# A change to a kernel

A Trainium2 kernel in raw Bass. Each change is traced through the code before it is run; then its result is given, and at the end why.

## The inputs

The reference program's inputs, by name, type and shape:

~~~text
x: float32 [64, 64, 256]
cond_256: float32 [64, 64]
cond_64: float32 [64, 64]
mask_SxS_bk1: bool [64, 64]
L0_cond_input_basis: float32 [64, 256]
L0_cond_mode_to_rank: float32 [64, 64]
L0_cond_output_basis: float32 [64, 256]
L0_ffn_router_w: float32 [256, 8]
L0_ffn_router_b: float32 [8]
L0_ffn_W1: float32 [8, 256, 128]
L0_ffn_b1: float32 [8, 128]
L0_ffn_W2: float32 [8, 128, 256]
L0_ffn_b2: float32 [8, 256]
L1_cond_Wq: float32 [256, 256]
L1_cond_Wk: float32 [256, 256]
L1_cond_Wv: float32 [256, 256]
L1_cond_Wo: float32 [256, 256]
L1_cond_rms_scale: float32 [256]
L1_cond_Wc: float32 [512, 64]
L1_cond_bc: float32 [512]
L1_ffn_clip_x: float32 [1]
L1_ffn_clip_down: float32 [1]
L1_ffn_w_gate: float32 [704, 256]
L1_ffn_w_up: float32 [704, 256]
L1_ffn_w_down: float32 [256, 704]
~~~

## The kernel

This version passes the check below. Parts that the changes do not touch are left out, as marked.

~~~python
from contextlib import ExitStack
import concourse.bass as bass
from concourse import mybir
F32 = mybir.dt.float32
F32R = mybir.dt.float32r
BF16 = mybir.dt.bfloat16
U8 = mybir.dt.uint8
ALU = mybir.AluOpType
ACT = mybir.ActivationFunctionType
AX_X = mybir.AxisListType.X
RMAX = bass.bass_isa.ReduceOp.max
RADD = bass.bass_isa.ReduceOp.add
P = 128
D = 256
KT = D // P
BATCH = 64
SEQ = 64
TOK = BATCH * SEQ
CH = 512
CHUNKS = TOK // CH
CB = CH // SEQ
TILES = CH // P
R = 64
NE = 8
HEADS = 16
DH = D // HEADS
HH = HEADS // KT
HP = HH // 2
PAIRS = BATCH // 2
FF = 704
MT = -(-FF // P)
TAIL = FF - (MT - 1) * P
EPS_GRAM = 1e-4
EPS_RMS = 1e-6
SCALE = DH ** -0.5
QMAX = 127.0
MAGIC = 12582912.0
MASKED = -2.0 ** 127
class Order:
    def __init__(self, engine, sem, base=0):
        self.engine, self.sem, self.base, self.n = engine, sem, base, 0
    def add(self, instruction):
        self.n += 1
        instruction.then_inc(self.sem, 1)
        return self.n
    def wait(self, n=None):
        self.engine.wait_ge(self.sem, self.base + (self.n if n is None else n))
    def link(self, instruction):
        self.add(instruction)
        self.wait()
def need(engine, sem, value):
    if not isinstance(value, int) or value > 0:
        engine.wait_ge(sem, value)
def bcast_mid(ap, n):
    return ap.unsqueeze(1).to_broadcast([ap.shape[0], n, ap.shape[1]])
def bcast_last(ap, n):
    return ap.unsqueeze(2).to_broadcast([ap.shape[0], ap.shape[1], n])
class Memory:
    def __init__(self, nc, scope, prefix):
        self.nc, self.scope, self.prefix = nc, scope, prefix
    def sb(self, name, shape, dt=F32):
        return self.scope.enter_context(self.nc.sbuf_tensor(self.prefix + name, shape, dt))
    def banks(self, n):
        return [self.scope.enter_context(self.nc.psum_tensor(f"{self.prefix}bank{i}", [P, CH], F32)) for i in range(n)]
    def sem(self, name):
        return self.scope.enter_context(self.nc.semaphore(self.prefix + name))
def prepare(nc, w, io):
    with ExitStack() as scope:
# ... lines 69 to 114 left out
        with nc.Block() as block:
            @block.sync
            def _(sp):
                sp.dma_start(raw[:, :], io["raw"]).then_inc(ld_chol, 16)
                sp.dma_start(ident[:, :], io["ident"]).then_inc(ld_chol, 16)
                sp.dma_start(w["below"][:, :], io["below"]).then_inc(ld_chol, 16)
                sp.dma_start(raw_t[:, :], io["raw_t"]).then_inc(ld_raw_t, 16)
                for i in range(2):
                    half = slice(i * R, (i + 1) * R)
                    sp.dma_start(ib_t[:, :, i, :], io["ib_t"]).then_inc(ld_proj, 16)
                    sp.dma_start(w["spec"][half, :], io["cond_t"]).then_inc(ld_proj, 16)
                for c in range(CHUNKS):
                    sp.dma_start(w["x"][:, :, c * CH:(c + 1) * CH], io["x"][c]).then_inc(ld_x[c], 16)
                sp.dma_start(w2_raw, io["w2"]).then_inc(ld_split, 16)
                for i, name in enumerate(("wq", "wk", "wv")):
                    sp.dma_start(qkv_raw[:, i, :, :], io[name]).then_inc(ld_split, 16)
                sp.dma_start(w["wo"][:, :, :], io["wo"]).then_inc(ld_late, 16)
                sp.wait_ge(ld_late, 16)
            @block.gpsimd
            def _(pool):
                nc.gpsimd.memset(b2_pad[:, :], 0.0).then_inc(b2_set, 1)
                nc.gpsimd.memset(w["rb"][:, :], 0.0).then_inc(pads_set, 1)
                nc.gpsimd.memset(rw[:, :, :], 0.0).then_inc(pads_set, 1)
                nc.gpsimd.memset(rows_gu[:, MT - 1, :], 1.0).then_inc(pads_set, 1)
                nc.gpsimd.memset(rows_gu[:, 2 * MT - 1, :], 1.0).then_inc(pads_set, 1)
                nc.gpsimd.memset(int_d[:, :, FF:MT * P], 0.0).then_inc(pads_set, 1)
                nc.gpsimd.memset(w["magic"][:, :], MAGIC).then_inc(pads_set, 1)
                nc.gpsimd.memset(w["mask_pad"][:, :, :, :], 0.0).then_inc(pads_set, 1)
                pool.wait_ge(b2_set, 1)
                for g in range(4):
                    pool.dma_start(b2_pad[32 * g:32 * g + NE, :], io["b2"]).then_inc(ld_b2, 16)
                pool.wait_ge(split_high, 1)
                nc.gpsimd.tensor_tensor(w["w2_low"][:, :, :], w2_raw, w["w2_high"][:, :, :].bitcast(F32),
                                        ALU.subtract).then_inc(split_low, 1)
                for i, name in enumerate(("wq", "wk", "wv")):
                    pool.wait_ge(split_high, 2 + i)
                    nc.gpsimd.tensor_tensor(w[name][:, 1, :, :], qkv_raw[:, i, :, :], w[name][:, 0, :, :].bitcast(F32),
                                            ALU.subtract).then_inc(split_low, 1)
# ... lines 153 to 223 left out
            def _(pe):
# ... lines 225 to 249 left out
                def turn(i):
                    pe.wait_ge(ints_ready, 1 if i < 3 else 2)
                    if i >= 2:
                        pe.wait_ge(turned_used, i - 1)
# ... lines 254 to 263 left out
                pe.wait_ge(ld_chol, 16 * 3)
                nc.tensor.matmul(bank[0][0:R, 0:R], raw[:, :], raw[:, :], start=True, stop=True).then_inc(gram_ready, 1)
                for j in range(R):
                    pe.wait_ge(row_used, j + 1)
                    nc.tensor.matmul(bank[0][0:R, 0:R + 1], ident[0:R, j:j + 1].to_broadcast([R, R]),
                                     elim[:, j:j + R + 1], start=True, stop=True).then_inc(row_ready, 1)
                    if j % 8 == 0:
                        project(j // 8)
# ... lines 272 to 279 left out
                pe.wait_ge(m_copied, 2)
                nc.tensor.matmul(bank[1][0:R, 0:R], inv_t[:, :], raw_t[:, :], start=True, stop=True).then_inc(q_ready, 1)
                pe.wait_ge(q_signed, 1)
                nc.tensor.transpose(bank[2][:, 0:R], q_t[:, :, :].rearrange("p a r -> p (a r)"),
# ... lines 284 to 406 left out
def route(nc, w):
    with ExitStack() as scope:
# ... lines 409 to 420 left out
        with nc.Block() as block:
            @block.tensor
            def _(pe):
                def hidden(c, first):
                    if not first:
                        pe.wait_ge(hid_scaled, c)
                    rhs = w["hid"][:, bass.ds(c * CH, CH)]
                    nc.tensor.matmul(bank[0][:, :], w["mix_high"][:, :], rhs, start=True, stop=False)
                    nc.tensor.matmul(bank[0][:, :], w["mix_low"][:, :], rhs, start=False, stop=True).then_inc(hid_ready, 1)
                def logit(c, first):
                    pe.wait_ge(hid_low, c + 1)
                    if not first:
                        pe.wait_ge(logit_copied, c)
                    rhs = w["hid"][:, bass.ds(c * CH, CH)]
                    nc.tensor.matmul(bank[1][:, :], w["rw_high"][:, :], rhs, start=True, stop=False)
                    nc.tensor.matmul(bank[1][:, :], w["rw_low"][:, :], rhs, start=False, stop=True).then_inc(logit_ready, 1)
                def turn(c, first):
                    pe.wait_ge(logit_copied, c + 1)
                    if not first:
                        pe.wait_ge(turned_used, c)
                    for t in range(TILES):
                        last = nc.tensor.transpose(bank[2][:, t * P:(t + 1) * P], logit_t[:, t * P:(t + 1) * P],
                                                   w["ident"][:, :])
                    last.then_inc(turned, 1)
                hidden(0, True)
                hidden(1, False)
                logit(0, True)
                turn(0, True)
                with pe.Fori(2, CHUNKS) as c:
                    hidden(c, False)
                    logit(c - 1, False)
                    turn(c - 1, False)
                logit(CHUNKS - 1, False)
                turn(CHUNKS - 1, False)
            @block.scalar
            def _(act):
                def high(c):
                    act.wait_ge(hid_scaled, c + 1)
                    nc.scalar.activation(w["hid"][:, bass.ds(c * CH, CH)], hid32[:, :], ACT.Copy).then_inc(hid_high, 1)
                def logit(c, first):
                    act.wait_ge(logit_ready, c + 1)
                    if not first:
                        act.wait_ge(turned, c)
                    nc.scalar.activation(logit_t[:, :], bank[1][:, :], ACT.Identity, bias=w["rb"][:, 0:1]).then_inc(logit_copied, 1)
                high(0)
                high(1)
                logit(0, True)
                with act.Fori(2, CHUNKS) as c:
                    high(c)
                    logit(c - 1, False)
                logit(CHUNKS - 1, False)
                act.wait_ge(gap_ready, 1)
                nc.scalar.activation(wt2[:, :], top[:, :], ACT.Exp).then_inc(exp_ready, 1)
            @block.vector
            def _(v):
                def scale(c, first):
                    v.wait_ge(hid_ready, c + 1)
                    if not first:
                        v.wait_ge(hid_low, c)
                    nc.vector.tensor_tensor(hid32[:, :].rearrange("p (b t) -> p b t", t=SEQ),
                                            bank[0][:, :].rearrange("p (b t) -> p b t", t=SEQ),
                                            bcast_last(w["rank"][:, bass.ds(c * CB, CB)], SEQ), ALU.mult).then_inc(hid_scaled, 1)
                    v.wait_ge(hid_high, c + 1)
                    part = w["hid"][R:P, bass.ds(c * CH, CH)]
                    nc.vector.tensor_tensor(part, hid32[R:P, :], part.bitcast(F32), ALU.subtract).then_inc(hid_low, 1)
                def gather(c):
                    v.wait_ge(turned, c + 1)
                    nc.vector.tensor_copy(logits[:, bass.ds(c * TILES, TILES), :],
                                          bank[2][:, :].rearrange("p (t n) -> p t n", n=P)[:, :, 0:NE]).then_inc(turned_used, 1)
                scale(0, True)
                scale(1, False)
                gather(0)
                with v.Fori(2, CHUNKS) as c:
                    scale(c, False)
                    gather(c - 1)
                gather(CHUNKS - 1)
                me = Order(v, dve)
                v.wait_ge(turned_used, CHUNKS)
                prio = bcast_mid(w["prio"][:, :], n_t)
                def best(values, maximum, pick):
                    me.link(nc.vector.tensor_reduce(maximum[:, :], values[:, :, :], AX_X, ALU.max))
                    me.link(nc.vector.tensor_tensor(a[:, :, :], values[:, :, :], bcast_last(maximum[:, :], NE), ALU.is_equal))
                    me.link(nc.vector.tensor_tensor(a[:, :, :], a[:, :, :], prio, ALU.mult))
                    me.link(nc.vector.tensor_reduce(top[:, :], a[:, :, :], AX_X, ALU.max))
                    me.link(nc.vector.tensor_tensor(pick[:, :, :], a[:, :, :], bcast_last(top[:, :], NE), ALU.is_equal))
                best(logits, max1, pick1)
                me.link(nc.vector.scalar_tensor_tensor(b[:, :, :], pick1[:, :, :], -3.0e38, logits[:, :, :], ALU.mult, ALU.add))
                best(b, max2, pick2)
                me.link(nc.vector.tensor_tensor(top[:, :], max2[:, :], max1[:, :], ALU.subtract))
                nc.vector.sem_inc(gap_ready, 1)
                v.wait_ge(exp_ready, 1)
                me.link(nc.vector.tensor_scalar(wt1[:, :], wt2[:, :], 1.0, None, ALU.add))
                me.link(nc.vector.reciprocal(wt1[:, :], wt1[:, :]))
                me.link(nc.vector.tensor_tensor(wt2[:, :], wt2[:, :], wt1[:, :], ALU.mult))
                me.link(nc.vector.tensor_tensor(pick1[:, :, :], pick1[:, :, :], bcast_last(wt1[:, :], NE), ALU.mult))
                me.link(nc.vector.tensor_tensor(pick2[:, :, :], pick2[:, :, :], bcast_last(wt2[:, :], NE), ALU.mult))
                me.link(nc.vector.tensor_tensor(a[:, :, :], pick1[:, :, :], pick2[:, :, :], ALU.add))
                me.link(nc.vector.tensor_copy(w["gate_high"][:, :, :], a[:, :, :]))
                me.link(nc.vector.tensor_tensor(w["gate_low"][:, :, :], a[:, :, :], w["gate_high"][:, :, :].bitcast(F32), ALU.subtract))
def experts(nc, w):
    with ExitStack() as scope:
        s = Memory(nc, scope, "moe_")
        bank = s.banks(8)
        out_bank, h1_bank, gate_bank, qkv_bank = bank[0:2], bank[2:4], bank[4:6], bank[6:8]
        gate_t = s.sb("gate_t", [P, CH], F32R)
        act_h = s.sb("act_h", [P, 2, CH])
        high, low = s.sb("high", [P, 2, CH], F32R), s.sb("low", [P, 2, CH], F32R)
        x2_high, x2_low = s.sb("x2_high", [P, KT, CH], F32R), s.sb("x2_low", [P, KT, CH], F32R)
        names = ("mask_ready", "mask_turned", "gate_copied", "h1_ready", "act_ready", "gate_ready", "gated_ready",
                 "high_ready", "low_ready", "gated_used", "out_ready", "x2_ready", "x2_high_ready", "x2_low_ready",
                 "qkv_ready", "qk_copied", "v_copied")
        (mask_ready, mask_turned, gate_copied, h1_ready, act_ready, gate_ready, gated_ready,
         high_ready, low_ready, gated_used, out_ready, x2_ready, x2_high_ready, x2_low_ready,
         qkv_ready, qk_copied, v_copied) = (s.sem(n) for n in names)
        big = w["big"]
        q_all = big[:, 0:KT * TOK].rearrange("p (t k n) -> p t k n", t=PAIRS, k=KT)
        k_all = big[:, KT * TOK:2 * KT * TOK].rearrange("p (t k n) -> p t k n", t=PAIRS, k=KT)
        v_all = big[:, 2 * KT * TOK:3 * KT * TOK].rearrange("p (t b h d) -> p t b h d", t=PAIRS, b=2, d=DH)
        AHEAD = 3
        VG = 2
        def chunks(engine, body):
            body(0, True, True)
            with engine.Fori(1, CHUNKS - 1) as c:
                body(c, False, True)
            body(CHUNKS - 1, False, False)
        def ahead(c, n, more, do):
            if n + AHEAD < NE:
                do(c, n + AHEAD)
            elif more:
                do(c + 1, n + AHEAD - NE)
        with nc.Block() as block:
            @block.tensor
            def _(pe):
                def mask_turn(c):
                    pe.wait_ge(mask_ready, c + 1)
                    need(pe, qk_copied, (c - 2) * 4 + 3)
                    for t in range(TILES):
                        last = nc.tensor.transpose(qkv_bank[0][:, t * P:(t + 1) * P],
                                                   w["mask_pad"][:, t, :, :].rearrange("p g n -> p (g n)"), w["ident"][:, :])
                    last.then_inc(mask_turned, 1)
                def first_layer(c, n):
                    need(pe, act_ready, c * NE + n - 1)
                    rhs = w["hid"][:, bass.ds(c * CH, CH)]
                    nc.tensor.matmul(h1_bank[n % 2][:, :], w["w1_high"][:, n * P:(n + 1) * P], rhs, start=True, stop=False)
                    nc.tensor.matmul(h1_bank[n % 2][:, :], w["w1_low"][:, n * P:(n + 1) * P], rhs,
                                     start=False, stop=True).then_inc(h1_ready, 1)
                    if n == 0:
                        pe.wait_ge(gate_copied, c + 1)
                    need(pe, gated_ready, c * NE + n - 1)
                    nc.tensor.matmul(gate_bank[n % 2][:, :], w["select"][:, n:n + 1].to_broadcast([P, P]), gate_t[:, :],
                                     start=True, stop=True).then_inc(gate_ready, 1)
                def bias(c):
                    for f in range(KT):
                        need(pe, x2_ready, (c - 1) * KT + f + 1)
                        nc.tensor.matmul(out_bank[f][:, :], w["b2_high"][:, f * P:(f + 1) * P], gate_t[:, :],
                                         start=True, stop=False, skip_group_check=True)
                def second_layer(c, n):
                    pe.wait_ge(low_ready, c * NE + n + 1)
                    for f in range(KT):
                        cols = slice(f * P, (f + 1) * P)
                        for weight, rows in ((w["w2_high"], high), (w["w2_high"], low), (w["w2_low"], high)):
                            last = nc.tensor.matmul(out_bank[f][:, :], weight[:, n, cols], rows[:, n % 2, :], start=False,
                                                    stop=n == NE - 1 and weight is w["w2_low"], skip_group_check=True)
                        if n == NE - 1:
                            last.then_inc(out_ready, 1)
                    nc.tensor.sem_inc(gated_used, 1) if n == NE - 1 else last.then_inc(gated_used, 1)
                def qkv(c, i):
                    if i == 0:
                        pe.wait_ge(x2_low_ready, c * KT + KT)
                        if not isinstance(c, int) or c < CHUNKS - 1:
                            pe.wait_ge(gate_copied, c + 2)
                    if i == 1:
                        need(pe, qk_copied, c * 4)
                    if 2 <= i < 4:
                        pe.wait_ge(v_copied, c * 2 + i - 1)
                    if i >= 4:
                        pe.wait_ge(qk_copied, c * 4 + i - 3)
                    passes = ((0, x2_high), (0, x2_low), (1, x2_high))
                    if i < VG:
                        for t in range(2):
                            at = (2 * i + t) * P
                            for k in range(KT):
                                for part, x2 in passes:
                                    last = nc.tensor.matmul(qkv_bank[i % 2][:, t * D:(t + 1) * D], x2[:, k, at:at + P],
                                                            w["wv"][:, part, k, :], start=k == 0 and x2 is x2_high and part == 0,
                                                            stop=k == KT - 1 and part == 1)
                    else:
                        weight = (w["wq"], w["wk"])[(i - VG) // 2]
                        for k in range(KT):
                            for part, x2 in passes:
                                last = nc.tensor.matmul(qkv_bank[i % 2][:, :], weight[:, part, k, (i % 2) * P:(i % 2 + 1) * P],
                                                        x2[:, k, :], start=k == 0 and x2 is x2_high and part == 0,
                                                        stop=k == KT - 1 and part == 1)
                    last.then_inc(qkv_ready, 1)
                def body(c, first, more):
                    bias(c)
                    for n in range(NE):
                        second_layer(c, n)
                        if n == 5 and more:
                            mask_turn(c + 1)
                        if n < 6 and not first:
                            qkv(c - 1, n)
                        ahead(c, n, more, first_layer)
                mask_turn(0)
                for n in range(AHEAD):
                    first_layer(0, n)
                chunks(pe, body)
                for i in range(6):
                    qkv(CHUNKS - 1, i)
            @block.scalar
            def _(act):
                def gates(c):
                    act.wait_ge(mask_turned, c + 1)
                    need(act, gate_ready, c * NE)
                    nc.scalar.activation(gate_t[:, :], qkv_bank[0][:, :], ACT.Copy).then_inc(gate_copied, 1)
                def high_part(c, n):
                    act.wait_ge(gated_ready, c * NE + n + 1)
                    need(act, gated_used, c * NE + n - 1)
                    nc.scalar.activation(high[:, n % 2, :], act_h[:, n % 2, :], ACT.Copy).then_inc(high_ready, 1)
                def gelu(c, n):
                    act.wait_ge(h1_ready, c * NE + n + 1)
                    need(act, low_ready, c * NE + n - 1)
                    nc.scalar.activation(act_h[:, n % 2, :], h1_bank[n % 2][:, :], ACT.Gelu,
                                         bias=w["b1"][:, n:n + 1]).then_inc(act_ready, 1)
                    if n > 0:
                        high_part(c, n - 1)
                    elif not isinstance(c, int) or c > 0:
                        high_part(c - 1, NE - 1)
                def x2_part(c):
                    for f in range(KT):
                        act.wait_ge(x2_ready, c * KT + f + 1)
                        need(act, qkv_ready, c * 6)
                        nc.scalar.activation(x2_high[:, f, :], w["x"][:, f, bass.ds(c * CH, CH)],
                                             ACT.Copy).then_inc(x2_high_ready, 1)
                def copy(c, i):
                    act.wait_ge(qkv_ready, c * 6 + i + 1)
                    dst = (q_all, k_all)[(i - VG) // 2][:, bass.ds(c * TILES, TILES), i % 2, :]
                    nc.scalar.activation(dst, qkv_bank[i % 2][:, :].rearrange("p (t n) -> p t n", n=P),
                                         ACT.Copy).then_inc(qk_copied, 1)
                def body(c, first, more):
                    for n in range(NE):
                        if n == 5 and more:
                            gates(c + 1)
                        if VG <= n < 6 and not first:
                            copy(c - 1, n)
                        ahead(c, n, more, gelu)
                        if n + AHEAD == NE and not more:
                            high_part(c, NE - 1)
                    x2_part(c)
                gates(0)
                for n in range(AHEAD):
                    gelu(0, n)
                chunks(act, body)
                for i in range(VG, 6):
                    copy(CHUNKS - 1, i)
            @block.vector
            def _(v):
                def low_part(c, n):
                    v.wait_ge(high_ready, c * NE + n + 1)
                    need(v, gated_used, c * NE + n - 1)
                    nc.vector.tensor_tensor(low[:, n % 2, :], act_h[:, n % 2, :], high[:, n % 2, :].bitcast(F32),
                                            ALU.subtract).then_inc(low_ready, 1)
                def weigh(c, n):
                    v.wait_ge(act_ready, c * NE + n + 1)
                    v.wait_ge(gate_ready, c * NE + n + 1)
                    nc.vector.tensor_tensor(act_h[:, n % 2, :], act_h[:, n % 2, :], gate_bank[n % 2][:, :],
                                            ALU.mult).then_inc(gated_ready, 1)
                    if n > 0:
                        low_part(c, n - 1)
                    elif not isinstance(c, int) or c > 0:
                        low_part(c - 1, NE - 1)
                def add(c):
                    for f in range(KT):
                        v.wait_ge(out_ready, c * KT + f + 1)
                        x = w["x"][:, f, bass.ds(c * CH, CH)]
                        nc.vector.tensor_tensor(x, out_bank[f][:, :], x, ALU.add).then_inc(x2_ready, 1)
                def x2_part(c):
                    for f in range(KT):
                        v.wait_ge(x2_high_ready, c * KT + f + 1)
                        v.wait_ge(x2_ready, c * KT + f + 1)
                        nc.vector.tensor_tensor(x2_low[:, f, :], w["x"][:, f, bass.ds(c * CH, CH)],
                                                x2_high[:, f, :].bitcast(F32), ALU.subtract).then_inc(x2_low_ready, 1)
                def copy(c, i):
                    v.wait_ge(qkv_ready, c * 6 + i + 1)
                    src = qkv_bank[i % 2][:, :].rearrange("p (t h j d) -> p t h j d", t=2, j=2, d=DH)
                    for b in range(2):
                        for j in range(2):
                            dst = v_all[j * SEQ:(j + 1) * SEQ, bass.ds(c * TILES + 2 * i, 2), b, :, :]
                            last = nc.vector.tensor_copy(dst, src[b * SEQ:(b + 1) * SEQ, :, :, j, :])
                    last.then_inc(v_copied, 1)
                def body(c, first, more):
                    for n in range(NE):
                        if n < VG and not first:
                            copy(c - 1, n)
                        if n == NE - 1:
                            add(c)
                        ahead(c, n, more, weigh)
                        if n + AHEAD == NE and not more:
                            low_part(c, NE - 1)
                    x2_part(c)
                for n in range(AHEAD):
                    weigh(0, n)
                chunks(v, body)
                for i in range(VG):
                    copy(CHUNKS - 1, i)
            @block.gpsimd
            def _(pool):
                def masks(c):
                    need(pool, mask_turned, c)
                    for part, g in ((w["gate_high"], 0), (w["gate_low"], 2)):
                        src = part[:, bass.ds(c * TILES, TILES), :].bitcast(F32)
                        for i in range(2):
                            last = nc.gpsimd.tensor_copy(w["mask_pad"][:, :, g + i, 0:NE], src)
                    last.then_inc(mask_ready, 1)
                masks(0)
                with pool.Fori(1, CHUNKS) as c:
                    masks(c)
def attention(nc, w):
    with ExitStack() as scope:
        s = Memory(nc, scope, "att_")
        bank = s.banks(8)
        score_bank, prob_bank, val_bank, proj_bank = bank[0:2], bank[2:4], bank[4:6], bank[6]
        q_s = s.sb("q_s", [P, KT, P])
# ... lines 744 to 753 left out
        names = ("q_copied", "k_ready_v", "k_ready_g", "v_copied", "v_cleared", "score_ready", "max_ready", "shift_ready",
                 "exp_ready", "sum_ready", "inv_ready", "norm_ready", "turned", "turned_copied", "val_ready",
                 "heads_v", "heads_a", "out_ready", "out_copied", "squared")
        (q_copied, k_ready_v, k_ready_g, v_copied, v_cleared, score_ready, max_ready, shift_ready,
         exp_ready, sum_ready, inv_ready, norm_ready, turned, turned_copied, val_ready,
         heads_v, heads_a, out_ready, out_copied, squared) = (s.sem(n) for n in names)
        big = w["big"]
        q_all = big[:, 0:KT * TOK].rearrange("p (t k n) -> p t k n", t=PAIRS, k=KT)
# ... lines 762 to 765 left out
        def live(t):
            return not isinstance(t, int) or 0 <= t < PAIRS
        def every_pair(engine, step):
            for t in range(lag):
                step(t)
            with engine.Fori(lag, PAIRS - 1) as t:
                step(t)
            for t in range(PAIRS - 1, PAIRS + lag):
                step(t)
        def unit(t, h):
            return 2 * t + h + 1
        def k_of(t, h, b):
            return k_all[:, bass.ds(t, 1), h, b, :].rearrange("p a n -> p (a n)")
        def value_part(h, i):
            return val_bank[h][:, :].rearrange("p (b i q) -> p i b q", b=2, i=HP)[32 * i:32 * i + 32, i, :, :]
        def heads_part(h, i):
            return heads_t[32 * i:32 * i + 32, h, :].rearrange("p (b q) -> p b q", b=2)
        with nc.Block() as block:
            @block.tensor
            def _(pe):
                def scores(t, h):
                    pe.wait_ge(q_copied, unit(t, h))
                    pe.wait_ge(k_ready_v if h == 0 else k_ready_g, t + 1)
                    need(pe, exp_ready, unit(t - 1, h))
                    for b in range(2):
                        half = slice(b * SEQ, (b + 1) * SEQ)
                        nc.tensor.matmul(score_bank[h][half, :], q_s[:, h, half],
                                         k_bd[:, h, b, :, :].rearrange("p h n -> p (h n)"),
                                         start=True, stop=False, skip_group_check=True)
                    nc.tensor.matmul(score_bank[h][:, :], w["ident_b"][:, :], bcast_mid(w["mask_neg"][:, :], HH),
                                     start=False, stop=False, skip_group_check=True).then_inc(score_ready, 1)
                def shift(t, h):
                    pe.wait_ge(max_ready, unit(t, h))
                    nc.tensor.matmul(score_bank[h][:, :], w["ident_b"][:, :], bcast_last(neg_max[:, h, :], SEQ),
                                     start=False, stop=True, skip_group_check=True).then_inc(shift_ready, 1)
                def turn(t, h):
                    pe.wait_ge(norm_ready, unit(t, h))
                    need(pe, turned_copied, unit(t - 1, h))
                    for i in range(HP):
                        last = nc.tensor.transpose(prob_bank[h][:, i * P:(i + 1) * P], normed[:, h, i * P:(i + 1) * P],
                                                   w["ident"][:, :])
                    last.then_inc(turned, 1)
                def values(t, h):
                    pe.wait_ge(turned_copied, unit(t, h))
                    pe.wait_ge(v_copied, unit(t, h))
                    need(pe, heads_v, unit(t - 1, h))
                    need(pe, heads_a, unit(t - 1, h))
                    prob = probs_t[:, h, :].rearrange("p (i b q) -> p b i q", i=HP, b=2)
                    for b in range(2):
                        last = nc.tensor.matmul(val_bank[h][:, b * 256:(b + 1) * 256],
                                                v_bd[:, h, b, :, :, :].rearrange("p i j d -> p (i j d)"),
                                                prob[:, b, :, :], start=True, stop=True)
                    last.then_inc(val_ready, 1)
                def project(t):
                    pe.wait_ge(heads_v, unit(t, 1))
                    pe.wait_ge(heads_a, unit(t, 1))
                    need(pe, squared, t)
                    for h in range(KT):
                        last = nc.tensor.matmul(proj_bank[:, 0:D], heads_t[:, h, :], w["wo"][:, h, :],
                                                start=h == 0, stop=h == KT - 1)
                    last.then_inc(out_ready, 1)
                def step(t):
                    if live(t):
                        scores(t, 0)
                    if live(t - 3):
                        project(t - 3)
                    if live(t - 1):
                        shift(t - 1, 1)
                    if live(t - 2):
                        turn(t - 2, 1)
                        values(t - 2, 0)
                    if live(t):
                        scores(t, 1)
                        shift(t, 0)
                    if live(t - 1):
                        turn(t - 1, 0)
                    if live(t - 2):
                        values(t - 2, 1)
                every_pair(pe, step)
            @block.vector
            def _(v):
                def keys(t):
                    need(v, score_ready, unit(t - 1, 0))
                    for b in range(2):
                        last = nc.vector.tensor_tensor(k_bd[:, 0, b, :, :], bcast_mid(k_of(t, 0, b), HH),
                                                       bcast_last(w["heads"][:, :], SEQ), ALU.mult)
                    last.then_inc(k_ready_v, 1)
                def maximum(t, h):
                    v.wait_ge(score_ready, unit(t, h))
                    need(v, shift_ready, unit(t - 1, h))
                    nc.vector.tensor_reduce(neg_max[:, h, :], score_bank[h][:, :].rearrange("p (h n) -> p h n", n=SEQ),
                                            AX_X, ALU.max, negate=True).then_inc(max_ready, 1)
                def sum_up(t, h):
                    v.wait_ge(exp_ready, unit(t, h))
                    nc.vector.tensor_reduce(sums[:, h, :], probs[:, h, :].rearrange("p (h n) -> p h n", n=SEQ),
                                            AX_X, ALU.add).then_inc(sum_ready, 1)
                    v.wait_ge(sum_ready, unit(t, h))
                    need(v, norm_ready, unit(t - 1, h))
                    nc.vector.reciprocal(inv[:, h, :], sums[:, h, :]).then_inc(inv_ready, 1)
                def heads(t, h):
                    v.wait_ge(val_ready, unit(t, h))
                    need(v, out_ready, t)
                    for i in range(2):
                        last = nc.vector.tensor_copy(heads_part(h, i), value_part(h, i))
                    last.then_inc(heads_v, 1)
                def keep(t):
                    v.wait_ge(out_ready, t + 1)
                    v.wait_ge(q_copied, unit(t, 1))
                    nc.vector.tensor_copy(out_all[:, bass.ds(t, 1), :].rearrange("p a n -> p (a n)"),
                                          proj_bank[:, 0:D]).then_inc(out_copied, 1)
                def step(t):
                    if live(t):
                        maximum(t, 0)
                    if live(t + 1):
                        keys(t + 1)
                    if live(t - 1):
                        sum_up(t - 1, 1)
                    if live(t - 3):
                        keep(t - 3)
                    if live(t - 2):
                        heads(t - 2, 0)
                    if live(t):
                        maximum(t, 1)
                        sum_up(t, 0)
                    if live(t - 2):
                        heads(t - 2, 1)
                keys(0)
                every_pair(v, step)
            @block.gpsimd
            def _(pool):
                def keys(t):
                    need(pool, score_ready, unit(t - 1, 1))
                    for b in range(2):
                        last = nc.gpsimd.tensor_tensor(k_bd[:, 1, b, :, :], bcast_mid(k_of(t, 1, b), HH),
                                                       bcast_last(w["heads"][:, :], SEQ), ALU.mult)
                    last.then_inc(k_ready_g, 1)
                def normalise(t, h):
                    pool.wait_ge(inv_ready, unit(t, h))
                    need(pool, turned, unit(t - 1, h))
                    nc.gpsimd.tensor_tensor(normed[:, h, :].rearrange("p (h n) -> p h n", n=SEQ),
                                            probs[:, h, :].rearrange("p (h n) -> p h n", n=SEQ),
                                            bcast_last(inv[:, h, :], SEQ), ALU.mult).then_inc(norm_ready, 1)
                def step(t):
                    if live(t - 1):
                        normalise(t - 1, 1)
                    if live(t):
                        normalise(t, 0)
                    if live(t + 1):
                        keys(t + 1)
                keys(0)
                nc.gpsimd.memset(v_bd[:, :, :, :, :, :], 0.0).then_inc(v_cleared, 1)
                every_pair(pool, step)
# ... lines 918 to 976 left out
def normalise(nc, w):
    with ExitStack() as scope:
# ... lines 979 to 992 left out
        xn = big[:, 2 * KT * TOK:3 * KT * TOK].rearrange("p (c k n) -> p c k n", c=CHUNKS, k=KT)
        def chunks(engine, body):
            body(0, 0)
            body(1, 1)
            with engine.Fori(1, CHUNKS // 2) as i:
                body(2 * i, 0)
                body(2 * i + 1, 1)
        with nc.Block() as block:
            @block.scalar
            def _(act):
                act.wait_ge(ms_ready, 1)
                nc.scalar.activation(root[:, :], ms[:, :], ACT.Sqrt).then_inc(root_ready, 1)
                act.wait_ge(inv_ready, 1)
                def body(c, k):
                    need(act, turned, (c - 1) * KT)
                    for t in range(TILES):
                        at = c * TILES + t
                        last = nc.scalar.activation(scaled[:, k, t, :], out_all[:, bass.ds(at, 1), :].rearrange("p a n -> p (a n)"),
                                                    ACT.Copy, scale=inv[:, bass.ds(at, 1)])
                    last.then_inc(scaled_ready, 1)
                chunks(act, body)
            @block.tensor
            def _(pe):
                def body(c, k):
                    pe.wait_ge(scaled_ready, c + 1)
                    for f in range(KT):
                        need(pe, gained_ready, (c - 2) * KT + f + 1)
                        for t in range(TILES):
                            last = nc.tensor.transpose(bank[2 * k + f][:, t * P:(t + 1) * P], scaled[:, k, t, f * P:(f + 1) * P],
                                                       w["ident"][:, :])
                        last.then_inc(turned, 1)
                chunks(pe, body)
            @block.vector
            def _(v):
                me = Order(v, dve)
                nc.vector.tensor_scalar(ms[:, :], w["sq_sum"][:, :], 1.0 / D, EPS_RMS, ALU.mult, ALU.add).then_inc(ms_ready, 1)
                v.wait_ge(root_ready, 1)
                me.link(nc.vector.reciprocal(inv[:, :], root[:, :]))
                me.link(nc.vector.tensor_tensor(ms[:, :], ms[:, :], inv[:, :], ALU.mult))
                me.link(nc.vector.tensor_tensor(root[:, :], root[:, :], ms[:, :], ALU.add))
                me.link(nc.vector.tensor_scalar(root[:, :], root[:, :], 0.5, None, ALU.mult))
                me.link(nc.vector.reciprocal(inv[:, :], root[:, :]))
                nc.vector.tensor_scalar(inv[:, :], inv[:, :], w["no_key"][:, 0:1], None, ALU.add).then_inc(inv_ready, 1)
                def body(c, k):
                    for f in range(KT):
                        v.wait_ge(turned, c * KT + f + 1)
                        need(v, shifted, (c - 1) * KT + f + 1)
                        nc.vector.tensor_tensor(gained[:, f, :].rearrange("p (b t) -> p b t", t=SEQ),
                                                bank[2 * k + f][:, :].rearrange("p (b t) -> p b t", t=SEQ),
                                                bcast_last(w["gain"][:, f, bass.ds(c * CB, CB)], SEQ),
                                                ALU.mult).then_inc(gained_ready, 1)
                    v.wait_ge(shifted, (c + 1) * KT)
                    nc.vector.tensor_reduce(part_max[:, bass.ds(c, 1)], xn[:, bass.ds(c, 1), :, :].rearrange("p a k n -> p (a k n)"),
                                            AX_X, ALU.max, apply_absolute_value=True).then_inc(max_ready, 1)
                chunks(v, body)
                v.wait_ge(max_ready, CHUNKS)
                nc.vector.tensor_reduce(top[:, 0:1], part_max[:, :], AX_X, ALU.max).then_inc(top_ready, 1)
                v.wait_ge(all_ready, 2)
                me.link(nc.vector.tensor_tensor(top[:, 1:2], top[:, 1:2], nan_sum[:, :], ALU.add))
                quant_scale(nc, me, w, top[:, 1:2], 0)
            @block.gpsimd
            def _(pool):
                def body(c, k):
                    for f in range(KT):
                        pool.wait_ge(gained_ready, c * KT + f + 1)
                        nc.gpsimd.tensor_tensor(xn[:, bass.ds(c, 1), f, :].rearrange("p a (b t) -> p (a b) t", t=SEQ),
                                                gained[:, f, :].rearrange("p (b t) -> p b t", t=SEQ),
                                                bcast_last(w["shift"][:, f, bass.ds(c * CB, CB)], SEQ),
                                                ALU.add).then_inc(shifted, 1)
                chunks(pool, body)
                nc.gpsimd.partition_all_reduce(nan_sum[:, :], w["no_key"][:, :], P, RADD).then_inc(all_ready, 1)
                pool.wait_ge(top_ready, 1)
                nc.gpsimd.partition_all_reduce(top[:, 1:2], top[:, 0:1], P, RMAX).then_inc(all_ready, 1)
# ... lines 1066 to 1071 left out
def ffn_in(nc, w):
    with ExitStack() as scope:
# ... lines 1074 to 1090 left out
        def live(c):
            return not isinstance(c, int) or c < CHUNKS
        def chunks(engine, body):
            body(0, 0)
            body(1, 1)
            with engine.Fori(1, CHUNKS // 2 - 1) as i:
                body(2 * i, 0)
                body(2 * i + 1, 1)
            body(CHUNKS - 2, 0)
            body(CHUNKS - 1, 1)
        with nc.Block() as block:
            @block.scalar
            def _(act):
                def quantise(c):
                    need(act, xq_ready, c)
                    nc.scalar.activation(shifted[:, :, :], xn[:, bass.ds(c, 1), :, :].rearrange("p a k n -> p (a k) n"),
                                         ACT.Identity, scale=w["quant"][:, 1:2], bias=w["magic"][:, 0:1]).then_inc(magic_added, 1)
                def body(c, k):
                    for i in range(MT):
                        act.wait_ge(gate_ready, c * MT + i + 1)
                        need(act, h_ready, c * MT + i - 2)
                        nc.scalar.activation(silu[0:rows(i), i % 3, :], gate_bank[i % 3][0:rows(i), :], ACT.Silu,
                                             scale=w["out_scale"][0:rows(i), i:i + 1]).then_inc(silu_ready, 1)
                        if i == 1 and live(c + 1):
                            quantise(c + 1)
                quantise(0)
                chunks(act, body)
            @block.tensor
            def _(pe):
                def body(c, k):
                    pe.wait_ge(xq_ready, c + 1)
                    for i in range(MT):
                        for side, out, ready, used in ((0, gate_bank, gate_ready, silu_ready), (1, up_bank, up_ready, h_ready)):
                            need(pe, used, c * MT + i - 2)
                            for f in range(KT):
                                at = (f * 2 * MT + side * MT + i) * P
                                last = nc.tensor.matmul(out[i % 3][0:rows(i), :], w["gu_t"][:, at:at + rows(i)],
                                                        xq[:, k, f, :], start=f == 0, stop=f == KT - 1)
                            last.then_inc(ready, 1)
                chunks(pe, body)
            @block.vector
            def _(v):
                def quantise(c, k):
                    v.wait_ge(magic_added, c + 1)
                    nc.vector.tensor_scalar(shifted[:, :, :], shifted[:, :, :], MAGIC + QMAX, MAGIC - QMAX - 1,
                                            ALU.min, ALU.max).then_inc(clipped, 1)
                    v.wait_ge(clipped, c + 1)
                    need(v, up_ready, (c - 1) * MT)
                    nc.vector.tensor_scalar(xq[:, k, :, :], shifted[:, :, :], MAGIC, None, ALU.subtract).then_inc(xq_ready, 1)
                def body(c, k):
                    for i in range(MT):
                        v.wait_ge(silu_ready, c * MT + i + 1)
                        v.wait_ge(up_ready, c * MT + i + 1)
                        h = h_all[0:rows(i), bass.ds(c, 1), i, :].rearrange("p a n -> p (a n)")
                        nc.vector.scalar_tensor_tensor(h, up_bank[i % 3][0:rows(i), :],
                                                       w["out_scale"][0:rows(i), MT + i:MT + i + 1], silu[0:rows(i), i % 3, :],
                                                       ALU.mult, ALU.mult).then_inc(h_ready, 1)
                        if i == 2 and live(c + 1):
                            quantise(c + 1, 1 - k)
                        v.wait_ge(h_ready, c * MT + i + 1)
                        nc.vector.tensor_reduce(part_max[0:rows(i), bass.ds(c, 1), i], h, AX_X, ALU.max,
                                                apply_absolute_value=True).then_inc(max_ready, 1)
                me = Order(v, dve)
                me.link(nc.vector.memset(part_max[:, :, :], 0.0))
                quantise(0, 0)
                chunks(v, body)
                v.wait_ge(max_ready, CHUNKS * MT)
                nc.vector.tensor_reduce(top[:, 0:1], part_max[:, :, :].rearrange("p c m -> p (c m)"), AX_X,
                                        ALU.max).then_inc(top_ready, 1)
                v.wait_ge(all_ready, 1)
                quant_scale(nc, me, w, top[:, 1:2], 1)
            @block.gpsimd
            def _(pool):
                pool.wait_ge(top_ready, 1)
                nc.gpsimd.partition_all_reduce(top[:, 1:2], top[:, 0:1], P, RMAX).then_inc(all_ready, 1)
def ffn_out(nc, w, out):
    with ExitStack() as scope:
# ... lines 1168 to 1175 left out
        def h_of(c):
            return h_all[:, bass.ds(c, 1), :, :].rearrange("p a m n -> p (a m) n")
        def chunks(engine, body):
            body(0, 0, 0)
            body(1, 1, 0)
            with engine.Fori(1, CHUNKS // 2) as i:
                body(2 * i, 0, i)
                body(2 * i + 1, 1, i)
        with nc.Block() as block:
            @block.scalar
            def _(act):
                with act.Fori(0, CHUNKS) as c:
                    h = h_of(c)
                    nc.scalar.activation(h, h, ACT.Identity, scale=w["quant"][:, 3:4],
                                         bias=w["magic"][:, 0:1]).then_inc(magic_added, 1)
            @block.vector
            def _(v):
                def quantise(c, k):
                    v.wait_ge(magic_added, c + 1)
                    h = h_of(c)
                    nc.vector.tensor_scalar(h, h, MAGIC + QMAX, MAGIC - QMAX - 1, ALU.min, ALU.max).then_inc(clipped, 1)
                    v.wait_ge(clipped, c + 1)
                    need(v, down_ready, (c - 1) * KT)
                    nc.vector.tensor_scalar(hq[:, k, :, :], h, MAGIC, None, ALU.subtract).then_inc(hq_ready, 1)
                def finish(c, k, i):
                    need(v, stored[k], 16 * i)
                    for f in range(KT):
                        v.wait_ge(down_ready, c * KT + f + 1)
                        at = 2 * MT + f
                        nc.vector.scalar_tensor_tensor(y[:, k, f, :], bank[2 * k + f][:, :], w["out_scale"][:, at:at + 1],
                                                       w["x"][:, f, bass.ds(c * CH, CH)], ALU.mult, ALU.add).then_inc(y_ready, 1)
                quantise(0, 0)
                quantise(1, 1)
                finish(0, 0, 0)
                quantise(2, 0)
                finish(1, 1, 0)
                quantise(3, 1)
                finish(2, 0, 1)
                with v.Fori(2, CHUNKS // 2) as i:
                    quantise(2 * i, 0)
                    finish(2 * i - 1, 1, i - 1)
                    quantise(2 * i + 1, 1)
                    finish(2 * i, 0, i)
                finish(CHUNKS - 1, 1, CHUNKS // 2 - 1)
            @block.tensor
            def _(pe):
                def body(c, k, i):
                    pe.wait_ge(hq_ready, c + 1)
                    for f in range(KT):
                        need(pe, y_ready, (c - 2) * KT + f + 1)
                        for j in range(MT):
                            at = (j * KT + f) * P
                            last = nc.tensor.matmul(bank[2 * k + f][:, :], w["down_t"][:, at:at + P], hq[:, k, j, :],
                                                    start=j == 0, stop=j == MT - 1)
                        last.then_inc(down_ready, 1)
                chunks(pe, body)
            @block.sync
            def _(sp):
                def body(c, k, i):
                    sp.wait_ge(y_ready, (c + 1) * KT)
                    sp.dma_start(out[bass.ds(c, 1)].rearrange("a p k n -> p (a k) n"), y[:, k, :, :]).then_inc(stored[k], 16)
                chunks(sp, body)
                sp.wait_ge(stored[0], 16 * CHUNKS // 2)
                sp.wait_ge(stored[1], 16 * CHUNKS // 2)
# ... lines 1240 to 1299 left out
def kernel(**inputs):
# ... lines 1301 to 1304 left out
    def tiles(x):
        return x.reshape(-1, P, x.shape[-1]).transpose(1, 0, 2)
# ... lines 1307 to 1348 left out
    io = {name[3:]: nc.dram_tensor(name, v.shape, mybir.dt.from_np(v.dtype), kind="ExternalInput").ap()
          for name, v in arrays.items()}
    out = nc.dram_tensor("out", (CHUNKS, P, KT, CH), F32, kind="ExternalOutput").ap()
# ... lines 1352 to 1356 left out
~~~

## The check

Each version is built for the chip and then run in the instruction-level simulator with its race detector on. The run must end, and the outputs must be finite and agree with the reference within bounds. A version can fail by a data race, a semaphore race, a deadlock, NaN or inf, wrong values, a read of memory that it has not written, or a refusal by the build. The simulator fills memory that was never written with NaN and refuses most reads of bytes that still belong to an earlier tile. The race detector takes semaphore waits and drains, with what follows from them, as order. Queue order serves between TensorE's matmuls and transposes, except in the row-tile case below; on another engine it does not order a compute instruction's write after an earlier compute instruction's read, whatever the distance. It also counts as data races, when nothing orders them, two engines on one PSUM bank and 32-partition quadrant, reads included; two matmuls from different row tiles of one tiling mode into one bank and quadrant; and two Pool instructions in which different Q7 cores both read or both write the same 16 partitions, the cores being counted from each operand's start partition. A wait on an engine's compute instruction covers its earlier compute instructions. Most reads of SBUF or PSUM bytes last written under another tensor's name are refused, padding included.

## Change 1, to the kernel above

~~~diff
--- before.py
+++ after.py
@@ -537,10 +537,12 @@
         k_all = big[:, KT * TOK:2 * KT * TOK].rearrange("p (t k n) -> p t k n", t=PAIRS, k=KT)
         v_all = big[:, 2 * KT * TOK:3 * KT * TOK].rearrange("p (t b h d) -> p t b h d", t=PAIRS, b=2, d=DH)
         AHEAD = 3
+        BANK_STEPS = (0, 1, 2, 3, 4, 6)
         VG = 2
         def chunks(engine, body):
             body(0, True, True)
-            with engine.Fori(1, CHUNKS - 1) as c:
+            body(1, False, True)
+            with engine.Fori(2, CHUNKS - 1) as c:
                 body(c, False, True)
             body(CHUNKS - 1, False, False)
         def ahead(c, n, more, do):
@@ -548,6 +550,11 @@
                 do(c, n + AHEAD)
             elif more:
                 do(c + 1, n + AHEAD - NE)
+        def parts_free(engine, c, n):
+            if n == 1:
+                need(engine, out_ready, c * KT)
+            else:
+                need(engine, gated_used, c * (NE - 1) + max(n - 1, 0))
         with nc.Block() as block:
             @block.tensor
             def _(pe):
@@ -583,7 +590,8 @@
                                                     stop=n == NE - 1 and weight is w["w2_low"], skip_group_check=True)
                         if n == NE - 1:
                             last.then_inc(out_ready, 1)
-                    nc.tensor.sem_inc(gated_used, 1) if n == NE - 1 else last.then_inc(gated_used, 1)
+                    if n < NE - 1:
+                        last.then_inc(gated_used, 1)
                 def qkv(c, i):
                     if i == 0:
                         pe.wait_ge(x2_low_ready, c * KT + KT)
@@ -618,8 +626,8 @@
                         second_layer(c, n)
                         if n == 5 and more:
                             mask_turn(c + 1)
-                        if n < 6 and not first:
-                            qkv(c - 1, n)
+                        if n in BANK_STEPS and not first:
+                            qkv(c - 1, BANK_STEPS.index(n))
                         ahead(c, n, more, first_layer)
                 mask_turn(0)
                 for n in range(AHEAD):
@@ -635,17 +643,14 @@
                     nc.scalar.activation(gate_t[:, :], qkv_bank[0][:, :], ACT.Copy).then_inc(gate_copied, 1)
                 def high_part(c, n):
                     act.wait_ge(gated_ready, c * NE + n + 1)
-                    need(act, gated_used, c * NE + n - 1)
+                    parts_free(act, c, n)
                     nc.scalar.activation(high[:, n % 2, :], act_h[:, n % 2, :], ACT.Copy).then_inc(high_ready, 1)
                 def gelu(c, n):
                     act.wait_ge(h1_ready, c * NE + n + 1)
                     need(act, low_ready, c * NE + n - 1)
                     nc.scalar.activation(act_h[:, n % 2, :], h1_bank[n % 2][:, :], ACT.Gelu,
                                          bias=w["b1"][:, n:n + 1]).then_inc(act_ready, 1)
-                    if n > 0:
-                        high_part(c, n - 1)
-                    elif not isinstance(c, int) or c > 0:
-                        high_part(c - 1, NE - 1)
+                    high_part(c, n)
                 def x2_part(c):
                     for f in range(KT):
                         act.wait_ge(x2_ready, c * KT + f + 1)
@@ -661,11 +666,9 @@
                     for n in range(NE):
                         if n == 5 and more:
                             gates(c + 1)
-                        if VG <= n < 6 and not first:
-                            copy(c - 1, n)
+                        if n in BANK_STEPS[VG:] and not first:
+                            copy(c - 1, BANK_STEPS.index(n))
                         ahead(c, n, more, gelu)
-                        if n + AHEAD == NE and not more:
-                            high_part(c, NE - 1)
                     x2_part(c)
                 gates(0)
                 for n in range(AHEAD):
@@ -677,7 +680,7 @@
             def _(v):
                 def low_part(c, n):
                     v.wait_ge(high_ready, c * NE + n + 1)
-                    need(v, gated_used, c * NE + n - 1)
+                    parts_free(v, c, n)
                     nc.vector.tensor_tensor(low[:, n % 2, :], act_h[:, n % 2, :], high[:, n % 2, :].bitcast(F32),
                                             ALU.subtract).then_inc(low_ready, 1)
                 def weigh(c, n):
@@ -685,10 +688,7 @@
                     v.wait_ge(gate_ready, c * NE + n + 1)
                     nc.vector.tensor_tensor(act_h[:, n % 2, :], act_h[:, n % 2, :], gate_bank[n % 2][:, :],
                                             ALU.mult).then_inc(gated_ready, 1)
-                    if n > 0:
-                        low_part(c, n - 1)
-                    elif not isinstance(c, int) or c > 0:
-                        low_part(c - 1, NE - 1)
+                    low_part(c, n)
                 def add(c):
                     for f in range(KT):
                         v.wait_ge(out_ready, c * KT + f + 1)
@@ -715,8 +715,6 @@
                         if n == NE - 1:
                             add(c)
                         ahead(c, n, more, weigh)
-                        if n + AHEAD == NE and not more:
-                            low_part(c, NE - 1)
                     x2_part(c)
                 for n in range(AHEAD):
                     weigh(0, n)
~~~

### Trace

1. Hunks in order.
 - `BANK_STEPS = (0, 1, 2, 3, 4, 6)` is added, and `chunks` peels `body(1, False, True)`, so the Fori covers trips 2 to 6.
 - `parts_free(engine, c, n)` is added. It waits on `out_ready` or `gated_used`.
 - `second_layer` increments `gated_used` only for n < 7, and the `sem_inc` goes.
 - PE issues qkv piece 5 at step 6 instead of 5.
 - `high_part` waits through `parts_free`, and `gelu(c, n)` calls `high_part(c, n)` at once.
 - The ACT `copy` of piece 5 moves to step 6, and the tail `high_part` goes.
 - The DVE `low_part` and `weigh` get the same treatment, and the tail `low_part` goes.
 - Buffers touched: `act_h`, `high`, `low` (two slots each) and `qkv_bank` 0 and 1.

2. Peeled loop. Each of PE, ACT and DVE calls `chunks`, so trips are 0, 1, 2..6, 7: eight bodies on each. Pool keeps its own `Fori(1, CHUNKS)`. In `body(1)` c is an int, so waits of value 0 or below are skipped by `need`: `qkv(0, 1)` skips `qk_copied` 0 and ACT `x2_part(1)` waits `qkv_ready` 6. `mask_turn(2)` waits `qk_copied` (2-2)*4+3 = 3. These equal what a register trip would compute.

3. Does the new `gated_used` count match? Seven increments per chunk: `second_layer(c, n)` gives value 7c+n+1 for n = 0..6. Slot n % 2 was last used by n-2.
 - n = 2: wait 7c+1, which is `second_layer(c, 0)`.
 - n = 7: wait 7c+6, which is `second_layer(c, 5)`.
 - n = 0: wait 7c, which is `second_layer(c-1, 6)`, the last slot-0 user.
 - n = 1: `out_ready` 2c, both f matmuls of `second_layer(c-1, 7)`, the last slot-1 user.
 At c = 0, n = 0 and n = 1 give 0 and are skipped; the slots are fresh. With c = 3: n = 0 waits 21, n = 1 waits `out_ready` 6, n = 5 waits 25 (n = 3 gives 21+4 = 25). All counts agree.

4. Can `out_ready` or `gated_used` be met early by a different increment? Both are raised only by PE matmuls, and the Trainium skill's TensorE page says matmuls start and complete in program order. `out_ready` value 2c therefore means f = 1 of chunk c-1 has finished, and f = 0 before it. The wait is unambiguous. Attaching increments to matmuls is the completion signal that the PSUM page asks for.

5. Other readers of the slots. `high` slot n % 2 is also read by DVE `low_part(c, n-2)`. `second_layer(c, n-2)` waits `low_ready` c*8+n-1, so the value that ACT waits for covers that read. `act_h` slot: `gelu(c, n)` waits `low_ready` c*NE+n-1, meaning `low_part(c, n-2)` done, which itself waited `high_ready` of n-2 and followed `weigh`. So the ACT read in `high_part(c, n-2)` is ordered before the ACT overwrite without leaning on queue order. `weigh` waits `act_ready`; `low_part` waits `high_ready`, which follows `gated_ready`.

6. Does calling `high_part` at once make a cycle in the prologue? ACT: gates(0), gelu 0, high 0 (waits weigh 0), gelu 1, high 1, gelu 2 (waits low 0), high 2 (waits `gated_used` 1). DVE: weigh 0, low 0, weigh 1, low 1, weigh 2, low 2. PE: first_layer 0, 1, 2; the third needs `act_ready` 1 and `gated_ready` 1, both given. Then bias(0) and `second_layer(0, 0)` with `low_ready` 1. That raises `gated_used` to 1 and frees high 2 and low 2. No cycle.

7. Middle steps, chunk c. ACT step n runs high(n+3), needing `second_layer(n+1)`, which PE issues first thing in step n+1.
 - PE step 0: second_layer 0, qkv(c-1, 0), first_layer 3.
 - PE step 1: second_layer 1 needs low 1, finished during the chunk before; this frees high 3 and low 3.
 - PE step 3: qkv piece 3 needs `v_copied` of piece 1, by DVE step 1, which follows low 3 (needs second_layer 1). Available.
 - PE step 4: piece 4 needs copy 2, at ACT step 2 after high 4 (needs second_layer 2). Available.
 - PE step 5: second_layer 5, then `mask_turn(c+1)`, needing copy 4 at ACT step 4, after high 6 (needs second_layer 4). Available.
 - ACT step 4 then runs gelu 7 and high 7, needing `second_layer(5)`, issued ahead of `mask_turn`. ACT step 5 `gates(c+1)` follows, and PE's `first_layer(c+1, 0)` gets its `gate_copied`.

8. The moved piece 5. ACT step 5 ends with high(c+1, 0), needing 7(c+1), i.e. `second_layer(c, 6)`, at the head of PE step 6 and before qkv(c-1, 5). Then qkv(c-1, 5) needs `qk_copied` (c-1)*4+2, met by copy 3 at ACT step 3. ACT step 6 copies it. The wait value (c-1)*6+6 is unchanged because piece order is unchanged.

9. Chunk boundary. ACT and DVE step 6: high and low (c+1, 1) wait `out_ready` 2(c+1), from PE step 7, whose `second_layer(c, 7)` needs only low(c, 7) from DVE step 4. DVE step 7 does `add(c)` first, giving `x2_ready`; then low(c+1, 2) needs `second_layer(c+1, 0)`. PE reaches it after `bias(c+1)`, which needs that `add(c)`, and before qkv(c, 0), which needs `x2_part(c)` on ACT and DVE. So high 2 and low 2 clear, then `x2_part`, then qkv(c, 0). The order is acyclic, though tight: `second_layer` standing ahead of `qkv` closes it.

10. PSUM banks with piece 5 later. Bank 1: qkv(c, 1) waits `qk_copied` c*4, which includes copy 5 of chunk c-1. Bank 0: `mask_turn(c+1)` follows copy 4; qkv(c, 0) waits `gate_copied` c+2. `x2_high` reuse: `x2_part(c)` waits `qkv_ready` c*6, covering piece 5 at step 6. All are ordered.

11. Last chunk. `ahead` with `more` false stops at n = 4, where gelu 7, high 7, weigh 7 and low 7 run, so the removed tails leave nothing missing: eight `high_ready` and `low_ready` per chunk. qkv(6, 5) still runs at step 6. qkv(7, 0) has no gate wait, but bank 0's reader copy(6, 4) precedes ACT `x2_part(7)`, and `x2_high_ready` then `x2_low_ready` 16 cover it.

12. Legality. No new operand shapes appear; the register expressions `c * 7 + k` resemble the existing `c * 6 + k`. Functions left out elsewhere (`masks` partly, attention) are untouched, and `big` is written fully before the next block.

13. Weighing: no fault was found. The riskiest new access is the write of `high[:, 1, :]` at n = 1 of the next chunk against `second_layer(c-1, 7)`, closed by `need(engine, out_ready, c * KT)`. The tightest liveness point is step 9, and it closes. The forecast is a pass.

Verdict before the run: it passes the check (chance of passing: 92 in 100).

### Result

The version passed the check.

## Why change 1 passed

A near version failed with a semaphore race:

~~~text
SemaphoreRace: Activation (I-1981) waits for semaphore $167 moe_gated_used >= 7, which can be met by PE (I-1323) (incremented it to 7) and also by PE (I-1336) (incremented it to 8): on hardware the wait may pass after either.
~~~

From that version to this one:

~~~diff
--- before.py
+++ after.py
@@ -551,4 +551,9 @@
             elif more:
                 do(c + 1, n + AHEAD - NE)
+        def parts_free(engine, c, n):
+            if n == 1:
+                need(engine, out_ready, c * KT)
+            else:
+                need(engine, gated_used, c * (NE - 1) + max(n - 1, 0))
         with nc.Block() as block:
             @block.tensor
@@ -586,5 +591,6 @@
                         if n == NE - 1:
                             last.then_inc(out_ready, 1)
-                    nc.tensor.sem_inc(gated_used, 1) if n == NE - 1 else last.then_inc(gated_used, 1)
+                    if n < NE - 1:
+                        last.then_inc(gated_used, 1)
                 def qkv(c, i):
                     if i == 0:
@@ -638,5 +644,5 @@
                 def high_part(c, n):
                     act.wait_ge(gated_ready, c * NE + n + 1)
-                    need(act, gated_used, c * NE + n - 1)
+                    parts_free(act, c, n)
                     nc.scalar.activation(high[:, n % 2, :], act_h[:, n % 2, :], ACT.Copy).then_inc(high_ready, 1)
                 def gelu(c, n):
@@ -675,5 +681,5 @@
                 def low_part(c, n):
                     v.wait_ge(high_ready, c * NE + n + 1)
-                    need(v, gated_used, c * NE + n - 1)
+                    parts_free(v, c, n)
                     nc.vector.tensor_tensor(low[:, n % 2, :], act_h[:, n % 2, :], high[:, n % 2, :].bitcast(F32),
                                             ALU.subtract).then_inc(low_ready, 1)
~~~

The riskiest place is the reuse of the `high` and `low` slots across a chunk boundary, because `high_part(c, n)` now runs straight after its own `gelu`.

In the near version `second_layer` still ends a chunk with `nc.tensor.sem_inc(gated_used, 1)`. The message has Activation waiting for `moe_gated_used >= 7`, met by increments to 7 and to 8. With one increment per `second_layer`, the pair is the last matmul of `second_layer(0, 6)` and the `sem_inc` of `second_layer(0, 7)`; the wait is `high_part(1, 0)`, 1*8+0-1 = 7. The deciding rule is in the Trainium skill's PSUM page and is borne out by the message: a sequencer instruction waits only for dispatch of earlier work, so its increment may land before the matmul's. ACT could then overwrite slot 0 of `high` while PE reads it.

`if n < NE - 1:` leaves only matmul increments on `gated_used`, seven per chunk, and matmuls complete in program order. `parts_free` recounts to 7 for (1, 0) and uses `out_ready`, also matmul-raised, for n == 1.

The first kernel had the same `sem_inc` and wait. There `high_part(1, 0)` ran inside `gelu(1, 1)`, whose `h1_ready` 10 comes from `first_layer(1, 1)`, issued after `second_layer(0, 6)`. In the near version `gelu(1, 0)` waits only for 9, issued before it.

On a chip. No chip run of this version is shown, and a pass in the simulator leaves that open.

The trace in hindsight. The forecast was right. Step 4 decided it: it asked whether another increment could meet the new waits early and closed that on matmul-only increments completing in order. Step 3 supplied the count; recounted, second_layer(0, 6) gives 7 and the wait for (1, 0) is 7, and (3, 5) gives 25. The trace never said why the old `sem_inc` had been safe in the first kernel, which is the danger that earlier calls expose. The pass settles the doubt about the tight boundary order in step 9 for the simulator. Step 12 slips in calling `masks` partly left out, since the `masks` of `experts` is printed whole; the copies there that fill `big` are printed too, but its allocation is not.

To carry over. When a consumer is moved earlier, check whether its semaphore also receives sequencer-only increments such as `sem_inc`, and whether a wait on a later matmul had been hiding their lack of order with matmul completion.
